# A change to a kernel

A Trainium2 kernel in Tile. Each change is traced through the code before it is run; then its result is given, and at the end why.

## The inputs

From the reference program:

~~~python
kernel_name = 'mk_conv_preact_d2_conv_nchw32_4fd965'
def setup_inputs(seed: int = 0):
    np.random.seed(seed)
    _w = jnp.asarray
    def _rec_inputs():
        import jax
        import jax.numpy as jnp
        _gk = jax.random.key(seed)
        x = -0.00033 + 1 * jax.random.normal(jax.random.fold_in(_gk, 1), (8, 32, 252, 252), jnp.float32)
        return x
    x = _rec_inputs()
    def _L0_conv_setup():
        import jax, jax.numpy as jnp
        import numpy as np
        key = jax.random.key(seed)
        k1, k2 = jax.random.split(key)
        x = jax.random.normal(k1, (8, 32, 252, 252), dtype=jnp.float32)
        weight = jax.random.normal(k2, (32, 32, 5, 5), dtype=jnp.float32)
        return {'x': x, 'weight': weight}
    _L0_conv_all = _L0_conv_setup()
    _L0_conv_in = {k: v for k, v in _L0_conv_all.items() if k in ('weight', )}
    del _L0_conv_all
    def _L1_conv_setup():
        import jax, jax.numpy as jnp
        import numpy as np
        key = jax.random.key(seed)
        k1, k2 = jax.random.split(key)
        x = jax.random.normal(k1, (8, 32, 252, 252), dtype=jnp.float32)
        weight = jax.random.normal(k2, (32, 32, 5, 5), dtype=jnp.float32)
        return {'x': x, 'weight': weight}
    _L1_conv_all = _L1_conv_setup()
    _L1_conv_in = {k: v for k, v in _L1_conv_all.items() if k in ('weight', )}
    del _L1_conv_all
    return {
        "x": x,
        "L0_conv_weight": _L0_conv_in["weight"],
        "L1_conv_weight": _L1_conv_in["weight"],
    }
~~~

## The kernel

This version passes the check below.

~~~python
from contextlib import ExitStack
import concourse.bass as bass
import concourse.tile as tile
from concourse import mybir
from concourse.masks import make_identity
from concourse._compat import with_exitstack
F32 = mybir.dt.float32
BF16 = mybir.dt.bfloat16
AF = mybir.ActivationFunctionType
ALU = mybir.AluOpType
AX = mybir.AxisListType
E = mybir.EngineType
P = 128
Q = 32
EPS = 1e-5
SLOT = 15.3
@with_exitstack
def tile_conv_preact_x2(ctx: ExitStack, tc: tile.TileContext, x: bass.AP, w0: bass.AP, w1: bass.AP, out: bass.AP):
    nc = tc.nc
    B, C, H, W = x.shape
    K = w0.shape[1]
    assert (C, K, H, W) == (32, 5, 252, 252)
    NB = H // 2
    NT = 4
    ROWS = 4 * NT
    NCH = 8
    WIN = (NB + 2, NB + 3)
    WOUT = (NB, NB + 1)
    WMAX = WIN[1]
    NPIX = NB * NB
    PIECE = 1134
    NPIECE = NPIX // PIECE
    NU = 6 * 3 * P
    const = ctx.enter_context(tc.tile_pool(name="const", bufs=1))
    xpool = ctx.enter_context(tc.tile_pool(name="xpool", bufs=2))
    spool = ctx.enter_context(tc.tile_pool(name="spool", bufs=2))
    ypool = ctx.enter_context(tc.tile_pool(name="ypool", bufs=9))
    tpool = ctx.enter_context(tc.tile_pool(name="tpool", bufs=2))
    vpool = ctx.enter_context(tc.tile_pool(name="vpool", bufs=1))
    cpool = ctx.enter_context(tc.tile_pool(name="cpool", bufs=2))
    wpool = ctx.enter_context(tc.tile_pool(name="wpool", bufs=3))
    opool = ctx.enter_context(tc.tile_pool(name="opool", bufs=2))
    small = ctx.enter_context(tc.tile_pool(name="small", bufs=2))
    dram = ctx.enter_context(tc.tile_pool(name="dram", bufs=1, space=bass.MemoryType.DRAM))
    psum = ctx.enter_context(tc.tile_pool(name="psum", bufs=1, space=bass.MemoryType.PSUM))
    V, A, G, T, S = nc.vector, nc.scalar, nc.gpsimd, nc.tensor, nc.sync
    stt = V.scalar_tensor_tensor
    table = []
    def at(t: float, fn, *args, **kw):
        table.append((t, len(table), fn, args, kw))
    m24 = [psum.tile([P, 512], F32, tag=f"m{k}", name=f"m{k}") for k in (2, 4)]
    m13 = psum.tile([P, 2, 512], F32, tag="m13", name="m13")
    sums05 = [psum.tile([P, 512], F32, tag=f"sums{k}", name=f"sums{k}") for k in (0, 5)]
    extra = psum.tile([P, 2, 512], F32, tag="extra", name="extra")
    def open_sums():
        for bank in sums05:
            for q in range(4):
                T.matmul(bank[:, q * P : (q + 1) * P], ident, ident, start=(q == 0), stop=True, skip_group_check=True)
    def quad(cp: int, rp: int) -> slice:
        q = 2 * cp + rp
        return slice(q * Q, (q + 1) * Q)
    quads = [(cp, rp) for cp in range(2) for rp in range(2)]
    halves = [slice(0, 64), slice(64, 128)]
    def runs(rows):
        got = []
        for i, r in enumerate(rows):
            if got and r == got[-1][1] + 2 * got[-1][2]:
                got[-1][2] += 1
            else:
                got.append([i, r, 1])
        return got
    def image_row(r: int) -> int:
        if r < 0:
            return -r if r == -1 else 0
        return {252: 250, 253: 249, 254: 2, 255: 3, 256: 3}.get(r, r)
    xs, xtail = {}, {}
    def load(b: int, c: int, lo: int, n: int):
        if lo == ROWS:
            xtail[b] = small.tile([P, 2, 256], F32, tag="xtail", name=f"xtail_{b}")
        elif lo == 0:
            xs[b, c] = xpool.tile([P, ROWS, 256], F32, tag="xs", name=f"xs_{b}_{c}")
        t = xtail[b] if lo == ROWS else xs[b, c][:, lo : lo + n]
        q0 = c * ROWS + lo
        for cp, rp in quads[: 2 if once(b, c) else 4]:
            rows = [image_row(2 * (q0 + i) - 3 + rp) for i in range(n)]
            for i, r, m in runs(rows):
                S.dma_start(t[quad(cp, rp), i : i + m, 1 - cp : 1 - cp + W], x[b, :, r : r + 2 * m - 1 : 2, :])
    def borders(b: int, c: int, lo: int, n: int):
        t = xtail[b] if lo == ROWS else xs[b, c][:, lo : lo + n]
        G.tensor_copy(t[0:64, :, 0:255:254], t[0:64, :, 2:251:248])
        if once(b, c):
            G.tensor_copy(t[0:64, :, 253:254], t[0:64, :, 251:252])
            G.tensor_copy(t[0:64, :, 255:256], t[0:64, :, 3:4])
        else:
            G.tensor_copy(t[64:128, :, 252:253], t[64:128, :, 250:251])
            G.tensor_copy(t[64:128, :, 254:255], t[64:128, :, 2:3])
    def even_columns(b: int, c: int, lo: int, n: int):
        t = xs[b, c][:, lo : lo + n]
        A.copy(t[64:128, :, 0:256:2], t[0:64, :, 1:256:2])
    def once(b: int, c: int) -> bool:
        return b == 0 and c < 4
    def parts(b: int, c: int):
        if once(b, c):
            return ((0, 10), (10, 6)) if c == 0 else ((0, 2), (2, 14))
        return ((0, ROWS),) + (((ROWS, 2),) if c == NCH - 1 else ())
    ident = const.tile([P, P], F32, tag="ident", name="ident")
    member = const.tile([P, C // 2], F32, tag="member", name="member")
    member2 = const.tile([P, C // 2], F32, tag="member2", name="member2")
    avg = {}
    coef = const.tile([P, 5], F32, tag="coef", name="coef")
    eye = const.tile([P, Q], F32, tag="eye", name="eye")
    resid = const.tile([P, 6, Q], F32, tag="resid", name="resid")
    def matrices():
        avg_yy = const.tile([P, 4, C // 2, 2], F32, tag="avg_yy", name="avg_yy")
        avg_sy = const.tile([P, 4, C // 2, 2], F32, tag="avg_sy", name="avg_sy")
        avg_ss = const.tile([P, C // 2, 8], F32, tag="avg_ss", name="avg_ss")
        V.tensor_reduce(member, ident.rearrange("p (g j) -> p g j", j=8), axis=AX.X, op=ALU.add)
        for q in range(4):
            for e in range(2):
                G.tensor_scalar(avg_sy[:, q, :, e], member, 1.0 / 8, None, ALU.mult)
        for j in range(8):
            G.tensor_scalar(avg_ss[:, :, j], member, 1.0 / 8, None, ALU.mult)
        V.tensor_reduce(member2, ident.rearrange("p (q g e) -> p g q e", q=4, e=2), axis=AX.XY, op=ALU.add)
        for q in range(4):
            for e in range(2):
                G.tensor_scalar(avg_yy[:, q, :, e], member2, 1.0 / 8, None, ALU.mult)
        avg["yy"] = avg_yy.rearrange("p q g e -> p (q g e)")
        avg["sy"] = avg_sy.rearrange("p q g e -> p (q g e)")
        avg["ss"] = avg_ss.rearrange("p g j -> p (g j)")
        for i, v in enumerate((1.0, -3.0, 3.0, 6.0, -1.0)):
            V.memset(coef[:, i : i + 1], v)
    GR = ((0.25, -1 / 6, -1 / 6, 1 / 24, 1 / 24, 0.0), (0.0, -1 / 6, 1 / 6, 1 / 12, -1 / 12, 0.0))
    def residual():
        gr = const.tile([P, 6], F32, tag="gr", name="gr")
        for cp, rp in quads:
            for k in range(6):
                G.memset(gr[quad(cp, rp), k : k + 1], GR[1 - rp][k])
        V.tensor_reduce(eye, ident.rearrange("p (q o) -> p o q", o=Q), axis=AX.X, op=ALU.add)
        for k in range(6):
            V.tensor_scalar(resid[:, k, :], eye, gr[:, k : k + 1], None, ALU.mult)
    stats, norm = {}, {}
    def begin_sums(b: int, l: int):
        n = (NPIECE, 4 * NCH)[l]
        stats[b, l] = (
            small.tile([P, 2, n], F32, tag=f"acc{l}", name=f"acc_{b}_{l}"),
            small.tile([P, 1], F32, tag=f"negk{l}", name=f"negk_{b}_{l}"),
        )
        if l == 1:
            G.memset(stats[b, l][0], 0.0)
    def first_sum(b: int, l: int, i: int, n: int, src, junk, reduce: bool = False):
        if i == 0:
            begin_sums(b, l)
        acc, negk = stats[b, l]
        if reduce:
            V.tensor_reduce(acc[:, 0, i : i + 1], src, axis=AX.X, op=ALU.add)
        else:
            A.activation(junk, src, AF.Identity, accum_out=acc[:, 0, i : i + 1])
        if i == 0:
            A.activation(negk, acc[:, 0, 0:1], AF.Copy, scale=-1.0 / n)
    def second_sum(b: int, l: int, i: int, src, junk):
        acc, negk = stats[b, l]
        A.activation(junk, src, AF.Square, bias=negk, accum_out=acc[:, 1, i : i + 1])
    pieces = {}
    def load_piece(b: int, i: int):
        src = x[b].rearrange("ch h w -> (ch h w)").rearrange("(p n) -> p n", p=P)
        if b == 0:
            t = ypool.tile([P, PIECE], F32, tag="y", name=f"st_{b}_{i}")
        else:
            t = spool.tile([P, PIECE], F32, tag="st", name=f"st_{b}_{i}")
        parts = 3 if (b, i) == (0, NPIECE - 1) else 1
        m = PIECE // parts
        for j in range(parts):
            S.dma_start(t[:, j * m : (j + 1) * m], src[:, i * PIECE + j * m : i * PIECE + (j + 1) * m])
        pieces[b, i] = t
    def piece_sums(b: int, i: int, reduce: bool = False):
        t = pieces.pop((b, i))
        first_sum(b, 0, i, PIECE, t, t, reduce)
        second_sum(b, 0, i, t, t)
    SUMMED = (0, 3, 6, 8, 11)
    OTHERS = tuple(i for i in range(NPIECE) if i not in SUMMED)
    bn = const.tile([P, 3 * len(OTHERS), 6], F32, tag="bn", name="bn")
    bn_sums = const.tile([P, 6], F32, tag="bn_sums", name="bn_sums")
    def first_sums(i: int):
        t = pieces[0, i]
        if i in SUMMED:
            j = SUMMED.index(i)
            junk = vpool.tile([P, PIECE], BF16, tag="junk", name=f"junk_0_{i}")
            first_sum(0, 0, j, PIECE, t, junk)
            second_sum(0, 0, j, t, junk)
        else:
            j, n = OTHERS.index(i), PIECE // 3
            for k in range(3):
                V.bn_stats(bn[:, 3 * j + k, :], t[:, k * n : (k + 1) * n])
    def summed_moments():
        n, f = len(SUMMED) * PIECE, len(SUMMED) / NPIECE
        acc, negk = stats[0, 0]
        tot = tiny("tot", 0, 0, 2)
        V.tensor_reduce(tot, acc[:, :, 0 : len(SUMMED)], axis=AX.X, op=ALU.add)
        mv = bn_sums[:, 0:2]
        V.tensor_scalar(mv, tot, 1.0 / n, None, ALU.mult)
        dk = tiny("dk", 0, 0)
        V.tensor_add(dk, mv[:, 0:1], negk)
        nvar = bn_sums[:, 2:3]
        stt(nvar, dk, dk, mv[:, 1:2], ALU.mult, ALU.subtract)
        V.tensor_scalar(nvar, nvar, f, None, ALU.mult)
        chain[0, 0] = [mv, nvar]
    def other_moments():
        V.bn_aggr(bn_sums[:, 3:5], bn)
    def first_mean():
        f = len(OTHERS) / NPIECE
        mva, nvara = chain[0, 0]
        ba = bn_sums[:, 3:5]
        diff = bn_sums[:, 5:6]
        V.tensor_sub(diff, ba[:, 0:1], mva[:, 0:1])
        mv = tiny("mv", 0, 0, 2)
        stt(mv[:, 0:1], diff, f, mva[:, 0:1], ALU.mult, ALU.add)
        chain[0, 0] = [mv, nvara, diff, ba]
    def first_variance():
        f = len(OTHERS) / NPIECE
        mv, nvara, diff, ba, pm = chain[0, 0]
        sq = tiny("sq", 0, 0)
        stt(sq, diff, -f * (1 - f), diff, ALU.mult, ALU.mult)
        nvar = tiny("nvar", 0, 0)
        stt(nvar, ba[:, 1:2], -f, nvara, ALU.mult, ALU.add)
        V.tensor_add(nvar, nvar, sq)
        chain[0, 0] = [mv, nvar, pm]
    def root_table():
        t = tiny("std", 0, 0)
        A.activation(t, coef[:, 0:1], AF.Sqrt)
    def tiny(name: str, b: int, l: int, n: int = 1):
        return small.tile([P, n], F32, tag=name, name=f"{name}_{b}_{l}")
    chain = {}
    def moments(b: int, l: int):
        acc, negk = stats.pop((b, l))
        tot = tiny("tot", b, l, 2)
        V.tensor_reduce(tot, acc, axis=AX.X, op=ALU.add)
        mv = tiny("mv", b, l, 2)
        V.tensor_scalar(mv, tot, 1.0 / NPIX, None, ALU.mult)
        dk = tiny("dk", b, l)
        V.tensor_add(dk, mv[:, 0:1], negk)
        nvar = tiny("nvar", b, l)
        stt(nvar, dk, dk, mv[:, 1:2], ALU.mult, ALU.subtract)
        chain[b, l] = [mv, nvar]
    def group_mean(b: int, l: int):
        mv = chain[b, l][0]
        pm = extra[:, 1, 509:511]
        T.matmul(pm[:, 0:1], avg[("ss", "yy")[l]], mv[:, 0:1], start=True, stop=True)
        if l == 0:
            T.matmul(pm[:, 1:2], avg["sy"], mv[:, 0:1], start=True, stop=True)
        chain[b, l].append(pm)
    def deviations(b: int, l: int):
        mv, nvar, pm = chain[b, l]
        n = 2 - l
        mean = tiny("mean", b, l, 2)
        V.tensor_copy(mean[:, 0:n], pm[:, 0:n])
        m = tiny(f"means{l}", b, l, 5)
        V.tensor_scalar(m, coef, mean[:, n - 1 : n], None, ALU.mult)
        dev = tiny("dev", b, l)
        V.tensor_sub(dev, mv[:, 0:1], mean[:, 0:1])
        sq = tiny("sq", b, l)
        stt(sq, dev, dev, nvar, ALU.mult, ALU.subtract)
        norm[b, l] = [None, m]
        chain[b, l] = [sq]
    def group_var(b: int, l: int):
        pv = extra[:, 1, 511:512]
        T.matmul(pv, avg[("sy", "yy")[l]], chain[b, l][0], start=True, stop=True)
        chain[b, l] = [pv]
    def variance(b: int, l: int):
        var = tiny("var", b, l)
        V.tensor_scalar(var, chain[b, l][0], EPS, None, ALU.add)
        std = tiny("std", b, l)
        A.activation(std, var, AF.Sqrt)
        chain[b, l] = [var, std]
    def inverse(b: int, l: int):
        var, std = chain.pop((b, l))
        inv = tiny("inv", b, l)
        V.reciprocal(inv, std)
        fix = tiny("fix", b, l)
        V.tensor_mul(fix, inv, inv)
        V.tensor_mul(fix, fix, var)
        V.tensor_scalar(fix, fix, -0.5, 1.5, ALU.mult, ALU.add)
        rstd = tiny(f"rstd{l}", b, l)
        V.tensor_mul(rstd, inv, fix)
        norm[b, l][0] = rstd
    def finish_stats(b: int, l: int, *times):
        for t, fn in zip(times, (moments, group_mean, deviations, group_var, variance, inverse)):
            at(t, fn, b, l)
    udram, uraw, wraw, scaled = {}, {}, {}, {}
    def load_weights(l: int, eng):
        t = ypool.tile([P, K, K, C], F32, tag="y", name=f"wraw{l}")
        for q in range(4):
            eng.dma_start(t[q * Q : (q + 1) * Q], (w0, w1)[l])
        wraw[l] = t
    def fill_blocks(l: int, blocks, v):
        for cp, rp in quads:
            for cq, rq in quads:
                rr = [i for i in range(3) if 0 <= 2 * i - rp + rq < K]
                cc = [i for i in range(3) if 0 <= 2 * i - cp + cq < K]
                a, e = 2 * rr[0] - rp + rq, 2 * cc[0] - cp + cq
                n, m = len(rr), len(cc)
                to = (2 * cq + rq) * Q
                v.tensor_copy(
                    blocks[quad(cp, rp), rr[0] : rr[0] + n, cc[0] : cc[0] + m, to : to + Q],
                    wraw[l][quad(cp, rp), a : a + 2 * n - 1 : 2, e : e + 2 * m - 1 : 2, :],
                )
                yield
    def first_blocks():
        blocks = wraw["b"] = ypool.tile([P, 3, 3, P], F32, tag="y", name="blocks0")
        G.memset(blocks, 0.0)
        for _ in fill_blocks(0, blocks, G):
            pass
    def first_transform():
        blocks = wraw["b"]
        u = uraw[0] = wpool.tile([P, 6, 3, P], F32, tag="u", name="uraw0")
        g2, g1, g0 = (blocks[:, i] for i in range(3))
        A.activation(u[:, 0], g0, AF.Copy, scale=0.25)
        A.copy(u[:, 5], g2)
        t = vpool.tile([P, 2, 3, P], F32, tag="s", name="g_sums")
        V.tensor_add(t[:, 0], g0, g2)
        V.tensor_add(u[:, 1], t[:, 0], g1)
        V.tensor_sub(u[:, 2], g1, t[:, 0])
        stt(t[:, 1], g2, 4.0, g0, ALU.mult, ALU.add)
        stt(u[:, 3], g1, 2.0, t[:, 1], ALU.mult, ALU.add)
        stt(u[:, 4], g1, -2.0, t[:, 1], ALU.mult, ALU.add)
        for k, f in ((2, 1 / 6), (4, 1 / 24), (1, -1 / 6), (3, 1 / 24)):
            A.activation(u[:, k], u[:, k], AF.Copy, scale=f)
    def transform_weights(l: int, v):
        blocks = ypool.tile([P, 3, 3, P], F32, tag="y", name=f"blocks{l}")
        v.memset(blocks, 0.0)
        yield from fill_blocks(l, blocks, v)
        u = wpool.tile([P, 6, 3, P], F32, tag="u", name=f"uraw{l}")
        g2, g1, g0 = (blocks[:, i] for i in range(3))
        for fn, *args in (
            (v.tensor_scalar, u[:, 0], g0, 0.25, None, ALU.mult),
            (v.tensor_copy, u[:, 5], g2),
            (v.tensor_add, u[:, 3], g0, g2),
            (v.tensor_add, u[:, 1], u[:, 3], g1),
            (v.tensor_scalar, u[:, 1], u[:, 1], -1 / 6, None, ALU.mult),
            (v.tensor_sub, u[:, 2], g1, u[:, 3]),
            (v.tensor_scalar, u[:, 2], u[:, 2], 1 / 6, None, ALU.mult),
            (v.tensor_scalar, g2, g2, 4.0, None, ALU.mult),
            (v.tensor_add, g0, g0, g2),
            (v.tensor_scalar, g1, g1, 2.0, None, ALU.mult),
            (v.tensor_add, u[:, 3], g0, g1),
            (v.tensor_scalar, u[:, 3], u[:, 3], 1 / 24, None, ALU.mult),
            (v.tensor_sub, u[:, 4], g0, g1),
            (v.tensor_scalar, u[:, 4], u[:, 4], 1 / 24, None, ALU.mult),
        ):
            fn(*args)
            yield
        uraw[l] = u
        while True:
            yield
    def keep_weights(l: int):
        d = dram.tile([P, NU], F32, tag=f"ud{l}", name=f"ud{l}")
        A.dma_start(d, uraw[l].rearrange("p k c q -> p (k c q)"))
        udram[l] = d
    def fetch_weights(b: int, l: int):
        u = wpool.tile([P, 6, 3, P], F32, tag="u", name=f"u_{b}_{l}")
        S.dma_start(u.rearrange("p k c q -> p (k c q)"), udram[l])
        scaled[b, l] = u
    def add_residual(eng, u, ks):
        for cp, rp in quads:
            to = (2 * (1 - cp) + (1 - rp)) * Q
            dst = u[quad(cp, rp), ks, 1 + cp, to : to + Q]
            eng.tensor_add(dst, dst, resid[quad(cp, rp), ks])
    def scale_weights(b: int, l: int):
        flat = scaled[b, l].rearrange("p k c q -> p (k c q)")
        A.activation(flat, flat, AF.Copy, scale=norm[b, l][0])
    def residual_blocks():
        t = ypool.tile([P, 2, 3, P], F32, tag="y", name="resid24")
        resid24.append(t)
        G.memset(t, 0.0)
        for cp, rp in quads:
            to = (2 * (1 - cp) + (1 - rp)) * Q
            G.tensor_copy(t[quad(cp, rp), :, 1 + cp, to : to + Q], resid[quad(cp, rp), 2:5:2])
    resid24 = []
    pairs = (slice(2, 5, 2), slice(1, 4, 2), slice(0, 6, 5))
    def scale_points(b: int, l: int, ks: slice):
        u, f = scaled[b, l], "p k c q -> p k (c q)"
        A.activation(u[:, ks].rearrange(f), u[:, ks].rearrange(f), AF.Copy, scale=norm[b, l][0])
    def first_weights(ks: slice):
        if (0, 0) not in scaled:
            scaled[0, 0] = wpool.tile([P, 6, 3, P], F32, tag="u", name="u_0_0")
        u, f = scaled[0, 0], "p k c q -> p k (c q)"
        A.activation(u[:, ks].rearrange(f), uraw[0][:, ks].rearrange(f), AF.Copy, scale=norm[0, 0][0])
    def first_point(k: int):
        if (0, 0) not in scaled:
            scaled[0, 0] = wpool.tile([P, 6, 3, P], F32, tag="u", name="u_0_0")
        stt(scaled[0, 0][:, k], uraw[0][:, k], norm[0, 0][0], resid24[0][:, k // 2 - 1], ALU.mult, ALU.add)
    ts = {}
    ytile, ytail = {}, {}
    def transform(t0: float, t1: float, b: int, l: int, c: int):
        wi = WIN[l]
        got = {}
        def source():
            if l == 0:
                nxt = xs[b, c + 1] if c + 1 < NCH else xtail[b]
                return xs[b, c][:, :, 0:256:2], nxt[:, :, 0:256:2]
            return ytile[b, c], ytile[b, c + 1] if c + 1 < NCH else ytail[b]
        def row_pairs(j0: int = 0, j1: int = NT):
            if j0 == 0:
                got["v"] = vpool.tile([P, ROWS, wi], F32, tag="v", name=f"v_{b}_{l}_{c}")
            v, (t, nxt) = got["v"], source()
            r0, r1 = 4 * j0, min(4 * j1, ROWS - 2)
            V.tensor_sub(v[:, r0:r1], t[:, r0 + 2 : r1 + 2], t[:, r0:r1])
            if j1 == NT:
                V.tensor_sub(v[:, r1:ROWS], nxt[:, 0:2], t[:, r1:ROWS])
            got["vt"] = v.rearrange("p (t i) w -> p t i w", i=4)
        def row_quads(j0: int = 0, j1: int = NT):
            if j0 == 0:
                got["u1"] = vpool.tile([P, NT, wi], F32, tag="u1", name=f"u1_{b}_{l}_{c}")
                got["u2"] = vpool.tile([P, NT, wi], F32, tag="u2", name=f"u2_{b}_{l}_{c}")
            u1, u2, (t, nxt) = got["u1"], got["u2"], source()
            r0, k1 = 4 * j0, min(j1, NT - 1)
            stt(u1[:, j0:j1], t[:, r0 + 1 : 4 * j1 : 4], -4.0, t[:, r0 + 3 : 4 * j1 : 4], ALU.mult, ALU.add)
            stt(u2[:, j0:k1], t[:, r0 + 2 : 4 * k1 : 4], -4.0, t[:, r0 + 4 : 4 * k1 + 1 : 4], ALU.mult, ALU.add)
            if j1 == NT:
                stt(u2[:, k1], t[:, ROWS - 2], -4.0, nxt[:, 0], ALU.mult, ALU.add)
        def point2(j0: int = 0, j1: int = NT):
            if j0 == 0:
                t = tpool.tile([P, 2, NT, wi], F32, tag="t24", bufs=1, name=f"t24_{b}_{l}_{c}")
                ts[b, l, c] = {0: t}
            V.tensor_sub(ts[b, l, c][0][:, 0, j0:j1], got["u2"][:, j0:j1], got["u1"][:, j0:j1])
        def point4(j0: int = 0, j1: int = NT):
            vt = got["vt"][:, j0:j1]
            stt(ts[b, l, c][0][:, 1, j0:j1], vt[:, :, 1], -2.0, vt[:, :, 2], ALU.mult, ALU.add)
        def point3():
            if (b, l, c) != order[0]:
                ts[b, l, c][1] = tpool.tile([P, 2, NT, wi], F32, tag="t13", name=f"t13_{b}_{l}_{c}")
            stt(ts[b, l, c][1][:, 1], got["vt"][:, :, 1], 2.0, got["vt"][:, :, 2], ALU.mult, ALU.add)
        def point1():
            if (b, l, c) == order[0]:
                ts[b, l, c][1] = tpool.tile([P, 2, NT, wi], F32, tag="t13", name=f"t13_{b}_{l}_{c}")
            stt(ts[b, l, c][1][:, 0], got["u2"], norm[b, l][1][:, 3:4], got["u1"], ALU.add, ALU.add)
        def points05():
            t = tpool.tile([P, NT, 2, wi], F32, tag="t05", name=f"t05_{b}_{l}_{c}")
            stt(t, got["vt"][:, :, 0:2], -4.0, got["vt"][:, :, 2:4], ALU.mult, ALU.add)
            ts[b, l, c][2] = t
        if (b, l, c) == order[0]:
            at(t0 - 33.3, row_quads, 0, 2)
            at(t0 - 31, point2, 0, 2)
            for fn in (row_pairs, point4):
                at(t0, fn, 0, 2)
            for fn in (row_quads, point2, row_pairs, point4):
                at(t0 + 0.2, fn, 2, 4)
            at(t0 + 4.9, point1)
            at(t0 + 5.5, point3)
            at(t0 + 6.2, points05)
        else:
            for dt, fn in ((0, row_pairs), (2, row_quads), (3.6, point2), (4.2, point4), (4.9, point3), (5.5, point1)):
                at(t0 + dt, fn)
            at(t1, points05)
    def conv(b: int, l: int, c: int, t0: float, t1: float, t2: float = 0.0, j0: int = 0, j1: int = NT, m05=None, later: float = 10.2):
        wo = WOUT[l]
        nt = j1 - j0
        n = nt * wo
        f = nt / NT
        first = (b, l, c) == order[0]
        got = {}
        def tiles(k: int):
            return (1 if (l, c, k) == (0, 0, 0) else 0), (nt - 1 if (c, j1, k) == (NCH - 1, NT, 5) else nt)
        def product(k: int, i: int, i0: int = 0, i1: int = nt):
            i0, i1 = max(i0, tiles(k)[0]), min(i1, tiles(k)[1])
            which, e = {2: (0, 0), 4: (0, 1), 1: (1, 0), 3: (1, 1), 0: (2, 0), 5: (2, 1)}[k]
            add = which == 2 and m05 is None
            ps = (m24[e], m13[:, e], sums05[e] if add else m05 and m05[e])[which]
            u, t = scaled[b, l], ts[b, l, c][which]
            rhs = t[:, :, e] if which == 2 else t[:, e]
            dst = ps[:, 0:n].rearrange("p (t w) -> p t w", t=nt)[:, i0:i1]
            T.matmul(
                dst, u[:, k, 2 - i, :], rhs[:, j0 + i0 : j0 + i1, i : i + wo],
                start=(i == 0 and not add), stop=(i == 2), skip_group_check=add,
            )
        def rows(a):
            return a.rearrange("p (t w) -> p t w", t=nt)
        def yrow(i: int):
            cols = slice(1, 1 + wo) if l == 0 else slice(0, wo)
            return got["y"][:, i : 4 * nt : 4, cols]
        def total(i: int):
            return {"accum_out": stats[b, 1][0][:, 0, 4 * c + i : 4 * c + i + 1]} if l == 0 else {}
        def evacuate(e: int):
            if e == 0:
                got["d"] = cpool.tile([P, 2, n], F32, tag="d", name=f"d_{b}_{l}_{c}_{j0}")
            m = norm[b, l][1]
            A.activation(got["d"][:, e], m24[e][:, 0:n], AF.Identity, bias=m[:, (1, 0)[e] : (2, 1)[e]])
        def sums():
            got["s"] = vpool.tile([P, 2, n], F32, tag="s", name=f"s_{b}_{l}_{c}_{j0}")
            V.tensor_add(got["s"], m13[:, :, 0:n], got["d"])
        def differences():
            V.tensor_sub(got["d"], m13[:, :, 0:n], got["d"])
        def inner():
            s, d = got["s"], got["d"]
            got["y"] = ypool.tile([P, 4 * nt, (WMAX, wo)[l]], F32, tag="y", name=f"y_{b}_{l}_{c}_{j0}")
            if l == 0:
                ytile[b, c] = got["y"]
                if c == 0:
                    begin_sums(b, 1)
            stt(yrow(1), rows(d[:, 1]), 2.0, rows(d[:, 0]), ALU.mult, ALU.add, **total(1))
            stt(yrow(2), rows(s[:, 1]), 4.0, rows(s[:, 0]), ALU.mult, ALU.add, **total(2))
        def parts05():
            s, d = got["s"], got["d"]
            to = (s[:, 0], d[:, 0]) if m05 else [a[:, 0:n] for a in sums05]
            V.tensor_add(to[0], s[:, 0], s[:, 1])
            stt(to[1], d[:, 1], 8.0, d[:, 0], ALU.mult, ALU.add)
        def outer(e: int):
            t = slice(*tiles(5 * e))
            dst, bias = yrow(3 * e)[:, t], norm[b, l][1][:, 2 + e : 3 + e]
            if m05:
                part = got[("s", "d")[e]][:, 0]
                stt(dst, rows(m05[e][:, 0:n])[:, t], bias, rows(part)[:, t], ALU.add, ALU.add, **total(3 * e))
            else:
                A.activation(dst, rows(sums05[e][:, 0:n])[:, t], AF.Identity, bias=bias, **total(3 * e))
        step = 2.55 * f
        for i, k in enumerate((2, 4, 1, 3)):
            for h in range(3):
                if first and i < 2:
                    for j in (0, 2):
                        at(t0 + 1.3 * i + step * j / 2 + 0.1 * h, product, k, h, j, j + 2)
                else:
                    at(t0 + step * (i + h / 3), product, k, h)
        for i, k in enumerate((0, 5)):
            for h in range(3):
                at((t1 - 2 * step if m05 else t1 + later) + step * (i + h / 3), product, k, h)
        at(t0 + (5.15 if first else 3.5 * f), evacuate, 0)
        at(t0 + 6.2 * f, evacuate, 1)
        at(t0 + 10.25 * f, sums)
        at(t0 + 11.4 * f, differences)
        at(t0 + 12.6 * f, inner)
        if m05:
            at(t0 + 13.9 * f, parts05)
            at(t1, outer, 0)
            at(t1, outer, 1)
        else:
            at(t1 + 1.5, parts05)
            at(t1 + later + 2.6, outer, 0)
            at(t2 + 0.05, outer, 1)
        if nt < NT:
            store_half(t1, b, c, j0 // 2, got)
        elif l == 0:
            keep(t1, t1 + 2 if m05 else t2 + 0.7, b, c, got)
        else:
            store(t2 + 0.7, b, c, got)
    def keep(t1: float, t2: float, b: int, c: int, got):
        def shift():
            acc, negk = stats[b, 1]
            A.activation(negk, acc[:, 0, 1:2], AF.Copy, scale=-1.0 / (NT * NB))
        def squares(i: int, j: slice, e: slice):
            acc, negk = stats[b, 1]
            src = got["y"].rearrange("p (j e) w -> p j e w", e=4)[:, j, e, 1 : 1 + NB]
            junk = vpool.tile([P, 2 * NT * NB], BF16, tag="junk", name=f"junk_{b}_{c}_{i}")
            n = (j.stop - j.start) * len(range(4)[e])
            dst = junk[:, 0 : n * NB].rearrange("p (j e w) -> p j e w", e=len(range(4)[e]), w=NB)
            at_ = 4 * c + i
            A.activation(dst, src, AF.Square, bias=negk, accum_out=acc[:, 1, at_ : at_ + 1])
        def reflect():
            lo, hi = (1 if c == 0 else 0), (ROWS - 1 if c == NCH - 1 else ROWS)
            y, copy, r = got["y"], A.copy, slice(lo, hi)
            copy(y[:, r, 0:1], y[:, r, 1:2])
            copy(y[0:64, r, NB + 1 : NB + 2], y[0:64, r, NB : NB + 1])
            copy(y[64:128, r, NB + 1 : NB + 2], y[64:128, r, NB - 1 : NB])
            copy(y[:, r, NB + 2 : NB + 3], y[:, r, 2:3])
            if c == 0:
                copy(y[:, 0, :], y[:, 1, :])
                t = ytail[b] = small.tile([P, 2, WMAX], F32, tag="ytail", name=f"ytail_{b}")
                copy(t, y[:, 2:4, :])
            if c == NCH - 1:
                for cp in range(2):
                    copy(y[quad(cp, 0), ROWS - 1, :], y[quad(cp, 0), ROWS - 2, :])
                    copy(y[quad(cp, 1), ROWS - 1, :], y[quad(cp, 1), ROWS - 3, :])
        if c == 0:
            at(t1 - 0.5, shift)
        at(t1 + (13.5 if t2 > t1 + 10 else 0.5), squares, 0, slice(0, NT), slice(1, 3))
        if 0 < c < NCH - 1:
            at(t2, squares, 1, slice(0, NT), slice(0, 4, 3))
        else:
            at(t2, squares, 1, slice(1 if c == 0 else 0, NT), slice(0, 1))
            at(t2, squares, 2, slice(0, NT if c == 0 else NT - 1), slice(3, 4))
        at(t2 + 1.2, reflect)
    def send_rows(b: int, c: int, h: int, s: int, got):
        o = got["o"]
        for rp in range(2):
            r = 2 * (c * ROWS + 8 * h + 4 * s) - 1 + rp
            use = [i for i in range(4) if 0 <= r + 2 * i < H]
            if not use:
                continue
            i, m = use[0], len(use)
            q = 2 * s + rp
            S.dma_start(
                out[b, :, r + 2 * i : r + 2 * i + 2 * m - 1 : 2, :], o[q * Q : (q + 1) * Q, i : i + m, 1 : 1 + W]
            )
    def store(t0: float, b: int, c: int, got):
        def interleave(h: int):
            o = got["o", h] = opool.tile([P, 4, 2 * WOUT[1]], F32, tag="o", name=f"o_{b}_{c}_{h}")
            for s in range(2):
                r, m = 8 * h + 4 * s, (3 if (c, h, s) == (NCH - 1, 1, 1) else 4)
                for cp in range(2):
                    A.copy(o[halves[s], 0:m, cp::2], got["y"][halves[cp], r : r + m, :])
        def send(h: int):
            got["o"] = got.pop(("o", h))
            for s in range(2):
                send_rows(b, c, h, s, got)
        at(t0, interleave, 0)
        at(t0 + 2.7, send, 0)
        at(t0 + 5.6, interleave, 1)
        at(t0 + 8.3, send, 1)
    def store_half(t0: float, b: int, c: int, h: int, got):
        def interleave(s: int, rows: slice, engines):
            if (s, rows.start) == (0, 1):
                got["o"] = opool.tile([P, 4, 2 * WOUT[1]], F32, tag="o", name=f"o_{b}_{c}_{h}")
            for cp in range(2):
                dst, src = got["o"][halves[s], rows, cp::2], got["y"][halves[cp], 4 * s : 4 * s + 4][:, rows]
                eng = engines[cp]
                (eng.copy if eng is A else eng.tensor_copy)(dst, src)
        for s in range(2):
            at(t0 - 0.2, interleave, s, slice(1, 3), (A, A))
            at(t0 + 1.4, interleave, s, slice(0, 1) if h and s else slice(0, 4, 3), (A, V) if h else (A, A))
            at(t0 + 1.4, send_rows, b, c, h, s, got)
    order = [(0, 0, c) for c in range(NCH)]
    for k in range((B - 1) * NCH):
        order += [(1 + k // NCH, 0, k % NCH), (k // NCH, 1, k % NCH)]
    order += [(B - 1, 1, c) for c in range(NCH)]
    for n in ((0, 1, 0), (B - 2, 1, NCH - 2)):
        i = order.index(n)
        order[i : i + 2] = order[i + 1], n
    inputs = [(b, c) for b in range(B) for c in range(NCH)]
    def begin(i: int) -> float:
        return i * SLOT - (5.1 if i > 1 else 0)
    t0 = -100.0
    at(t0, load_weights, 0, A)
    at(t0, make_identity, nc, ident)
    at(t0 + 0.1, matrices)
    at(t0 + 0.2, root_table)
    for i in range(7):
        at(t0, load_piece, 0, i)
    at(t0 + 4, first_blocks)
    for i in range(NPIECE):
        at(t0 + 5 + 1.5 * i, first_sums, i)
        if i + 7 < NPIECE:
            at(t0 + 5.1 + 1.5 * i, load_piece, 0, i + 7)
    at(t0 + 14, first_transform)
    at(t0 + 18, residual)
    head = [(inputs[i], part) for i in range(3) for part in parts(*inputs[i])]
    for i, (n, part) in enumerate(head):
        at(t0 + 26 + i / 10, load, *n, *part)
        at(t0 + (29.5, 60, 60, 70, 70.1, 75)[i], borders, *n, *part)
        at(t0 + (30.2, 62, 62.1, 71, 71.1, 100 + 8.5)[i], even_columns, *n, *part)
        if i == 3:
            at(t0 + 26 + i / 10, load_weights, 1, S)
    def warm(n: int, src):
        for _ in range(n):
            T.matmul(m13[:, 0, 0:P], ident, src[:, 0:P], start=True, stop=True)
    at(t0 + 25, open_sums)
    at(t0 + 26, lambda: warm(9, pieces[0, 12]))
    at(t0 + 27.5, other_moments)
    at(t0 + 24, summed_moments)
    at(t0 + 29, first_mean)
    at(t0 + 29.5, group_mean, 0, 0)
    at(t0 + 30, first_variance)
    at(t0 + 30, warm, 3, ident)
    at(t0 + 30.5, deviations, 0, 0)
    at(t0 + 31.5, group_var, 0, 0)
    at(t0 + 32, warm, 6, ident)
    at(t0 + 32.5, variance, 0, 0)
    at(t0 + 33.5, inverse, 0, 0)
    transform(t0 + 64, 0.0, *order[0])
    at(t0 + 19, residual_blocks)
    at(t0 + 63.7, first_point, 2)
    at(t0 + 63.9, first_point, 4)
    for i, ks in enumerate(pairs[1:]):
        at(t0 + 65 + i / 10, first_weights, ks)
        at(t0 + 68.95 + i / 10, lambda ks=ks: add_residual(V, scaled[0, 0], ks))
    at(1.0, keep_weights, 0)
    steps = transform_weights(1, G)
    for i in range(32):
        at(begin(i // 5) + 8.0, next, steps)
    at(begin(8), keep_weights, 1)
    for i, (b, l, c) in enumerate(order):
        t0, t1, t2 = (begin(i + j) for j in range(3))
        if i == 0:
            conv(b, l, c, t0, t1, m05=(extra[:, 0], extra[:, 1]))
        elif i + 1 == len(order):
            conv(b, l, c, t0, t0 + 12.75, 0.0, 0, 2, m05=(extra[:, 0], extra[:, 1]))
            conv(b, l, c, t0 + 12.75, t0 + 20.4, 0.0, 2, 4, m05=sums05)
        elif i + 2 == len(order):
            conv(b, l, c, t0, t1, t1 + 10.3, later=5.1)
        else:
            conv(b, l, c, t0, t1, t2)
        if i + 1 < len(order):
            transform(t0 + (1.6 if i < 2 else 2.9), t1 + 0.2, *order[i + 1])
            nb, nl, ncx = order[i + 1]
            k = inputs.index((nb, ncx)) + 2
            if nl == 0 and 2 < k < len(inputs):
                for part in parts(*inputs[k]):
                    at(t0 + 4.0, load, *inputs[k], *part)
                    at(t1 + 0.2, borders, *inputs[k], *part)
                    if once(*inputs[k]):
                        at(t1 + (0.3 if part[0] == 0 else 8.5), even_columns, *inputs[k], *part)
        if l == 0 and b + 1 < B:
            wide = 1 if b == 0 else 2
            if c == 0:
                for j in range(2):
                    at(begin(i - 1 if b else i) + 1.0, load_piece, b + 1, j)
            if c < NPIECE // 2:
                for j in range(2):
                    p = 2 * c + j
                    t = (t1 if wide == 2 and j else t0) + (7.0 + 2.7 * j if wide == 1 else 9.0)
                    at(t, piece_sums, b + 1, p)
                    if p + 2 < NPIECE:
                        at(t + 2.6, load_piece, b + 1, p + 2)
            if c == 2:
                at(t0 + 14, fetch_weights, b + 1, 0)
            if c == NCH - 1:
                finish_stats(b + 1, 0, *(t0 + t for t in (1.55, 5.05, 5.15, 7.6, 7.65, 7.7)))
                for j, ks in enumerate(pairs):
                    at(t0 + (10.5, 11.5, 12)[j], scale_points, b + 1, 0, ks)
                    at(t0 + (11.3, 12.3, 13)[j], lambda b=b, ks=ks: add_residual(G, scaled[b + 1, 0], ks))
        if l == 0 and c == NCH - 1:
            at(t2 + 0.1, fetch_weights, b, 1)
            finish_stats(b, 1, *(t2 + t for t in (2.89, 5.05, 5.15, 7.6, 7.65, 8.2)))
            for j, ks in enumerate(pairs):
                at(t2 + (9.1, 10.1, 13.6)[j], scale_points, b, 1, ks)
                at(t2 + (10.0, 12.0, 14.5)[j], lambda b=b, ks=ks: add_residual(G, scaled[b, 1], ks))
    with tc.manual_schedule(engines={E.PE, E.DVE, E.Activation, E.Pool, E.SP}):
        for _, _, fn, args, kw in sorted(table, key=lambda e: e[:2]):
            fn(*args, **kw)
_OUTS = [((8, 32, 252, 252), "float32")]
def kernel(**inputs):
    import numpy as _np
    import concourse.bacc as _bacc
    import concourse.tile as _tile
    from concourse import mybir as _mybir
    from concourse.bass_utils import run_bass_kernel_spmd as _run
    laid = {
        "x": _np.ascontiguousarray(inputs["x"]),
        "L0_conv_weight": _np.ascontiguousarray(_np.transpose(inputs["L0_conv_weight"], (1, 2, 3, 0))),
        "L1_conv_weight": _np.ascontiguousarray(_np.transpose(inputs["L1_conv_weight"], (1, 2, 3, 0))),
    }
    nc = _bacc.Bacc("TRN2", target_bir_lowering=False, num_devices=1)
    arrays, args = {}, []
    for name, a in laid.items():
        arrays[f"in_{name}_dram"] = a
        args.append(nc.dram_tensor(f"in_{name}_dram", a.shape, _mybir.dt.from_np(a.dtype), kind="ExternalInput").ap())
    for i, (shape, dtype) in enumerate(_OUTS):
        dt = _mybir.dt.from_np(_np.dtype(dtype))
        args.append(nc.dram_tensor(f"out_{i}_dram", shape, dt, kind="ExternalOutput").ap())
    with _tile.TileContext(nc) as tc:
        tile_conv_preact_x2(tc, *args)
    r = _run(nc, [arrays], core_ids=[0])
    got = tuple(r.results[0][f"out_{i}_dram"] for i in range(len(_OUTS)))
    return got[0]
~~~

## The check

Each version is built for the chip and then run in the instruction-level simulator with its race detector on. The run must end, and the outputs must be finite and agree with the reference within bounds. A version can fail by a data race, a semaphore race, a deadlock, NaN or inf, wrong values, a read of memory that it has not written, or a refusal by the build. The simulator fills memory that was never written with NaN and refuses most reads of bytes that still belong to an earlier tile. Tile gives a tile its slot at its first write; tiles of one tag take their slots in the order in which the code first writes them, while other ready work may be reordered; a deadlock over slots is found when the kernel is built.

## Change 1, to the kernel above

~~~diff
--- before.py
+++ after.py
@@ -49,11 +49,11 @@
     def at(t: float, fn, *args, **kw):
         table.append((t, len(table), fn, args, kw))
     m24 = [psum.tile([P, 512], F32, tag=f"m{k}", name=f"m{k}") for k in (2, 4)]
-    m13 = psum.tile([P, 2, 512], F32, tag="m13", name="m13")
+    pairs13 = psum.tile([P, 2, 512], F32, tag="pairs", name="pairs")
     sums05 = [psum.tile([P, 512], F32, tag=f"sums{k}", name=f"sums{k}") for k in (0, 5)]
     extra = psum.tile([P, 2, 512], F32, tag="extra", name="extra")
     def open_sums():
-        for bank in sums05:
+        for bank in sums05 + [pairs13[:, e] for e in range(2)]:
             for q in range(4):
                 T.matmul(bank[:, q * P : (q + 1) * P], ident, ident, start=(q == 0), stop=True, skip_group_check=True)
     def quad(cp: int, rp: int) -> slice:
@@ -107,7 +107,7 @@
     member = const.tile([P, C // 2], F32, tag="member", name="member")
     member2 = const.tile([P, C // 2], F32, tag="member2", name="member2")
     avg = {}
-    coef = const.tile([P, 5], F32, tag="coef", name="coef")
+    coef = const.tile([P, 2], F32, tag="coef", name="coef")
     eye = const.tile([P, Q], F32, tag="eye", name="eye")
     resid = const.tile([P, 6, Q], F32, tag="resid", name="resid")
     def matrices():
@@ -127,7 +127,7 @@
         avg["yy"] = avg_yy.rearrange("p q g e -> p (q g e)")
         avg["sy"] = avg_sy.rearrange("p q g e -> p (q g e)")
         avg["ss"] = avg_ss.rearrange("p g j -> p (g j)")
-        for i, v in enumerate((1.0, -3.0, 3.0, 6.0, -1.0)):
+        for i, v in enumerate((1.0, 6.0)):
             V.memset(coef[:, i : i + 1], v)
     GR = ((0.25, -1 / 6, -1 / 6, 1 / 24, 1 / 24, 0.0), (0.0, -1 / 6, 1 / 6, 1 / 12, -1 / 12, 0.0))
     def residual():
@@ -253,7 +253,7 @@
         n = 2 - l
         mean = tiny("mean", b, l, 2)
         V.tensor_copy(mean[:, 0:n], pm[:, 0:n])
-        m = tiny(f"means{l}", b, l, 5)
+        m = tiny(f"means{l}", b, l, 2)
         V.tensor_scalar(m, coef, mean[:, n - 1 : n], None, ALU.mult)
         dev = tiny("dev", b, l)
         V.tensor_sub(dev, mv[:, 0:1], mean[:, 0:1])
@@ -315,7 +315,7 @@
         g2, g1, g0 = (blocks[:, i] for i in range(3))
         A.activation(u[:, 0], g0, AF.Copy, scale=0.25)
         A.copy(u[:, 5], g2)
-        t = vpool.tile([P, 2, 3, P], F32, tag="s", name="g_sums")
+        t = cpool.tile([P, 2, 3, P], F32, tag="sd", name="g_sums")
         V.tensor_add(t[:, 0], g0, g2)
         V.tensor_add(u[:, 1], t[:, 0], g1)
         V.tensor_sub(u[:, 2], g1, t[:, 0])
@@ -432,7 +432,7 @@
         def point1():
             if (b, l, c) == order[0]:
                 ts[b, l, c][1] = tpool.tile([P, 2, NT, wi], F32, tag="t13", name=f"t13_{b}_{l}_{c}")
-            stt(ts[b, l, c][1][:, 0], got["u2"], norm[b, l][1][:, 3:4], got["u1"], ALU.add, ALU.add)
+            stt(ts[b, l, c][1][:, 0], got["u2"], norm[b, l][1][:, 1:2], got["u1"], ALU.add, ALU.add)
         def points05():
             t = tpool.tile([P, NT, 2, wi], F32, tag="t05", name=f"t05_{b}_{l}_{c}")
             stt(t, got["vt"][:, :, 0:2], -4.0, got["vt"][:, :, 2:4], ALU.mult, ALU.add)
@@ -463,8 +463,8 @@
         def product(k: int, i: int, i0: int = 0, i1: int = nt):
             i0, i1 = max(i0, tiles(k)[0]), min(i1, tiles(k)[1])
             which, e = {2: (0, 0), 4: (0, 1), 1: (1, 0), 3: (1, 1), 0: (2, 0), 5: (2, 1)}[k]
-            add = which == 2 and m05 is None
-            ps = (m24[e], m13[:, e], sums05[e] if add else m05 and m05[e])[which]
+            add = which == 1 or (which == 2 and m05 is None)
+            ps = (m24[e], pairs13[:, e], (m05 or sums05)[e])[which]
             u, t = scaled[b, l], ts[b, l, c][which]
             rhs = t[:, :, e] if which == 2 else t[:, e]
             dst = ps[:, 0:n].rearrange("p (t w) -> p t w", t=nt)[:, i0:i1]
@@ -479,38 +479,41 @@
             return got["y"][:, i : 4 * nt : 4, cols]
         def total(i: int):
             return {"accum_out": stats[b, 1][0][:, 0, 4 * c + i : 4 * c + i + 1]} if l == 0 else {}
+        def seed(e: int):
+            src, dst = m24[e][:, 0:n], pairs13[:, e, 0:n]
+            if e == 0:
+                A.activation(dst, src, AF.Identity, bias=norm[b, l][1][:, 0:1])
+            else:
+                A.copy(dst, src)
         def evacuate(e: int):
             if e == 0:
-                got["d"] = cpool.tile([P, 2, n], F32, tag="d", name=f"d_{b}_{l}_{c}_{j0}")
-            m = norm[b, l][1]
-            A.activation(got["d"][:, e], m24[e][:, 0:n], AF.Identity, bias=m[:, (1, 0)[e] : (2, 1)[e]])
-        def sums():
-            got["s"] = vpool.tile([P, 2, n], F32, tag="s", name=f"s_{b}_{l}_{c}_{j0}")
-            V.tensor_add(got["s"], m13[:, :, 0:n], got["d"])
-        def differences():
-            V.tensor_sub(got["d"], m13[:, :, 0:n], got["d"])
+                got["sd"] = cpool.tile([P, 3, n], F32, tag="sd", name=f"sd_{b}_{l}_{c}_{j0}")
+            A.copy(got["sd"][:, 1 + e], m24[e][:, 0:n])
+        def first_pair():
+            A.copy(got["sd"][:, 0], pairs13[:, 0, 0:n])
         def inner():
-            s, d = got["s"], got["d"]
+            sd, s1 = got["sd"], rows(pairs13[:, 1, 0:n])
+            s0, d0, d1 = (rows(sd[:, i]) for i in range(3))
+            stt(sd[:, 1:3], sd[:, 1:3], -2.0, pairs13[:, :, 0:n], ALU.mult, ALU.add)
             got["y"] = ypool.tile([P, 4 * nt, (WMAX, wo)[l]], F32, tag="y", name=f"y_{b}_{l}_{c}_{j0}")
             if l == 0:
                 ytile[b, c] = got["y"]
                 if c == 0:
                     begin_sums(b, 1)
-            stt(yrow(1), rows(d[:, 1]), 2.0, rows(d[:, 0]), ALU.mult, ALU.add, **total(1))
-            stt(yrow(2), rows(s[:, 1]), 4.0, rows(s[:, 0]), ALU.mult, ALU.add, **total(2))
+            stt(yrow(2), s1, 4.0, s0, ALU.mult, ALU.add, **total(2))
+            stt(yrow(1), d1, 2.0, d0, ALU.mult, ALU.add, **total(1))
         def parts05():
-            s, d = got["s"], got["d"]
-            to = (s[:, 0], d[:, 0]) if m05 else [a[:, 0:n] for a in sums05]
-            V.tensor_add(to[0], s[:, 0], s[:, 1])
-            stt(to[1], d[:, 1], 8.0, d[:, 0], ALU.mult, ALU.add)
+            sd, s1 = got["sd"], pairs13[:, 1, 0:n]
+            to = (sd[:, 0], sd[:, 1]) if m05 else [a[:, 0:n] for a in sums05]
+            V.tensor_add(to[0], s1, sd[:, 0])
+            stt(to[1], sd[:, 2], 8.0, sd[:, 1], ALU.mult, ALU.add)
         def outer(e: int):
             t = slice(*tiles(5 * e))
-            dst, bias = yrow(3 * e)[:, t], norm[b, l][1][:, 2 + e : 3 + e]
+            dst = yrow(3 * e)[:, t]
             if m05:
-                part = got[("s", "d")[e]][:, 0]
-                stt(dst, rows(m05[e][:, 0:n])[:, t], bias, rows(part)[:, t], ALU.add, ALU.add, **total(3 * e))
+                stt(dst, rows(m05[e][:, 0:n])[:, t], 0.0, rows(got["sd"][:, e])[:, t], ALU.add, ALU.add, **total(3 * e))
             else:
-                A.activation(dst, rows(sums05[e][:, 0:n])[:, t], AF.Identity, bias=bias, **total(3 * e))
+                A.activation(dst, rows(sums05[e][:, 0:n])[:, t], AF.Copy, **total(3 * e))
         step = 2.55 * f
         for i, k in enumerate((2, 4, 1, 3)):
             for h in range(3):
@@ -522,13 +525,14 @@
         for i, k in enumerate((0, 5)):
             for h in range(3):
                 at((t1 - 2 * step if m05 else t1 + later) + step * (i + h / 3), product, k, h)
-        at(t0 + (5.15 if first else 3.5 * f), evacuate, 0)
-        at(t0 + 6.2 * f, evacuate, 1)
-        at(t0 + 10.25 * f, sums)
-        at(t0 + 11.4 * f, differences)
-        at(t0 + 12.6 * f, inner)
+        for e in range(2):
+            t = t0 + (5.1 * f if e else 3.9 if first else 2.6 * f)
+            at(t, seed, e)
+            at(t + 0.1, evacuate, e)
+        at(t0 + 7.7 * f, first_pair)
+        at(t0 + 10.2 * f, inner)
         if m05:
-            at(t0 + 13.9 * f, parts05)
+            at(t0 + 12.9 * f, parts05)
             at(t1, outer, 0)
             at(t1, outer, 1)
         else:
@@ -540,7 +544,7 @@
         elif l == 0:
             keep(t1, t1 + 2 if m05 else t2 + 0.7, b, c, got)
         else:
-            store(t2 + 0.7, b, c, got)
+            store(t1 + 1.5 if m05 else t2 + 0.7, b, c, got)
     def keep(t1: float, t2: float, b: int, c: int, got):
         def shift():
             acc, negk = stats[b, 1]
@@ -576,7 +580,7 @@
         else:
             at(t2, squares, 1, slice(1 if c == 0 else 0, NT), slice(0, 1))
             at(t2, squares, 2, slice(0, NT if c == 0 else NT - 1), slice(3, 4))
-        at(t2 + 1.2, reflect)
+        at(t2 + (1.2 if t2 < t1 + 10 else 7.8), reflect)
     def send_rows(b: int, c: int, h: int, s: int, got):
         o = got["o"]
         for rp in range(2):
@@ -590,20 +594,20 @@
                 out[b, :, r + 2 * i : r + 2 * i + 2 * m - 1 : 2, :], o[q * Q : (q + 1) * Q, i : i + m, 1 : 1 + W]
             )
     def store(t0: float, b: int, c: int, got):
-        def interleave(h: int):
-            o = got["o", h] = opool.tile([P, 4, 2 * WOUT[1]], F32, tag="o", name=f"o_{b}_{c}_{h}")
-            for s in range(2):
-                r, m = 8 * h + 4 * s, (3 if (c, h, s) == (NCH - 1, 1, 1) else 4)
-                for cp in range(2):
-                    A.copy(o[halves[s], 0:m, cp::2], got["y"][halves[cp], r : r + m, :])
+        def interleave(h: int, s: int):
+            if s == 0:
+                got["o", h] = opool.tile([P, 4, 2 * WOUT[1]], F32, tag="o", name=f"o_{b}_{c}_{h}")
+            r, m = 8 * h + 4 * s, (3 if (c, h, s) == (NCH - 1, 1, 1) else 4)
+            for cp in range(2):
+                A.copy(got["o", h][halves[s], 0:m, cp::2], got["y"][halves[cp], r : r + m, :])
         def send(h: int):
             got["o"] = got.pop(("o", h))
             for s in range(2):
                 send_rows(b, c, h, s, got)
-        at(t0, interleave, 0)
-        at(t0 + 2.7, send, 0)
-        at(t0 + 5.6, interleave, 1)
-        at(t0 + 8.3, send, 1)
+        for i, t in enumerate((0, 3.3, 5.8, 7.8)):
+            at(t0 + t, interleave, i // 2, i % 2)
+        at(t0 + 4.6, send, 0)
+        at(t0 + 9.1, send, 1)
     def store_half(t0: float, b: int, c: int, h: int, got):
         def interleave(s: int, rows: slice, engines):
             if (s, rows.start) == (0, 1):
@@ -624,8 +628,9 @@
         i = order.index(n)
         order[i : i + 2] = order[i + 1], n
     inputs = [(b, c) for b in range(B) for c in range(NCH)]
+    at_once = (0, order.index((0, 1, 0)), order.index((B - 2, 1, NCH - 3)))
     def begin(i: int) -> float:
-        return i * SLOT - (5.1 if i > 1 else 0)
+        return i * SLOT + sum(5.1 if i == j + 1 else 0.0 for j in at_once[1:]) - (5.1 if i > 1 else 0.0)
     t0 = -100.0
     at(t0, load_weights, 0, A)
     at(t0, make_identity, nc, ident)
@@ -649,7 +654,7 @@
             at(t0 + 26 + i / 10, load_weights, 1, S)
     def warm(n: int, src):
         for _ in range(n):
-            T.matmul(m13[:, 0, 0:P], ident, src[:, 0:P], start=True, stop=True)
+            T.matmul(m24[0][:, 0:P], ident, src[:, 0:P], start=True, stop=True)
     at(t0 + 25, open_sums)
     at(t0 + 26, lambda: warm(9, pieces[0, 12]))
     at(t0 + 27.5, other_moments)
@@ -677,7 +682,7 @@
     at(begin(8), keep_weights, 1)
     for i, (b, l, c) in enumerate(order):
         t0, t1, t2 = (begin(i + j) for j in range(3))
-        if i == 0:
+        if i in at_once:
             conv(b, l, c, t0, t1, m05=(extra[:, 0], extra[:, 1]))
         elif i + 1 == len(order):
             conv(b, l, c, t0, t0 + 12.75, 0.0, 0, 2, m05=(extra[:, 0], extra[:, 1]))
@@ -704,23 +709,23 @@
             if c < NPIECE // 2:
                 for j in range(2):
                     p = 2 * c + j
-                    t = (t1 if wide == 2 and j else t0) + (7.0 + 2.7 * j if wide == 1 else 9.0)
+                    t = (t1 if wide == 2 and j else t0) + (8.6 + 2.5 * j if wide == 1 else 9.8)
                     at(t, piece_sums, b + 1, p)
                     if p + 2 < NPIECE:
                         at(t + 2.6, load_piece, b + 1, p + 2)
             if c == 2:
                 at(t0 + 14, fetch_weights, b + 1, 0)
             if c == NCH - 1:
-                finish_stats(b + 1, 0, *(t0 + t for t in (1.55, 5.05, 5.15, 7.6, 7.65, 7.7)))
+                finish_stats(b + 1, 0, *(t0 + t for t in (1.55, 2.54, 2.88, 5.04, 5.15, 5.9)))
                 for j, ks in enumerate(pairs):
-                    at(t0 + (10.5, 11.5, 12)[j], scale_points, b + 1, 0, ks)
-                    at(t0 + (11.3, 12.3, 13)[j], lambda b=b, ks=ks: add_residual(G, scaled[b + 1, 0], ks))
+                    at(t0 + (8.5, 9.4, 10.3)[j], scale_points, b + 1, 0, ks)
+                    at(t0 + (9.4, 11.3, 13)[j], lambda b=b, ks=ks: add_residual(G, scaled[b + 1, 0], ks))
         if l == 0 and c == NCH - 1:
             at(t2 + 0.1, fetch_weights, b, 1)
-            finish_stats(b, 1, *(t2 + t for t in (2.89, 5.05, 5.15, 7.6, 7.65, 8.2)))
+            finish_stats(b, 1, *(t2 + t for t in (2.89, 4.2, 4.3, 6.7, 6.8, 7.5)))
             for j, ks in enumerate(pairs):
-                at(t2 + (9.1, 10.1, 13.6)[j], scale_points, b, 1, ks)
-                at(t2 + (10.0, 12.0, 14.5)[j], lambda b=b, ks=ks: add_residual(G, scaled[b, 1], ks))
+                at(t2 + (8.5, 9.6, 13.6)[j], scale_points, b, 1, ks)
+                at(t2 + (9.4, 11.4, 14.5)[j], lambda b=b, ks=ks: add_residual(G, scaled[b, 1], ks))
     with tc.manual_schedule(engines={E.PE, E.DVE, E.Activation, E.Pool, E.SP}):
         for _, _, fn, args, kw in sorted(table, key=lambda e: e[:2]):
             fn(*args, **kw)
~~~

### Trace

1. The diff, in order.
- `m13` becomes `pairs13` (tag `pairs`, still two banks), and `open_sums` now covers it.
- `coef` and `means{l}` shrink from 5 columns to 2; `point1` reads column 1.
- `g_sums` moves from `vpool` tag `s` to `cpool` tag `sd`.
- `product` accumulates points 1 and 3 without `start`. `seed`, `evacuate`, `first_pair`, `inner`, `parts05` and `outer` are new or rewritten, most with new times.
- `store` is split in four, `reflect` comes later, `at_once` and `begin` change, `warm` moves to `m24[0]`, and the statistics and piece times move.

2. Algebra. In the old code the coefficients 1, -3, 3, 6 end as +mean on every output row; row 3 for example gets -8+3+6. In the new code `seed(0)` puts m2+mean in bank 0 and `seed(1)` puts m4 in bank 1, and the products add m1 and m3. So s0=m1+m2+mean and s1=m3+m4. `stt(sd[:, 1:3], sd[:, 1:3], -2.0, pairs13[:, :, 0:n], ...)` gives d0=m1-m2+mean and d1=m3-m4. Then 4·s1+s0, 2·d1+d0, s0+s1 and 8·d1+d0 each carry exactly +mean, so dropping the bias in `outer` agrees. `point1` needs 6·mean, which is column 1 of `(1.0, 6.0)`. `root_table` reads column 0, still 1.

3. Do products without `start` add onto a ScalarE seed? The Trainium skill's PSUM page says ScalarE writes leave `has_written` alone, and a matmul without `first_mm` adds only where the bit is set. `open_sums` runs at -75 on both banks: q=0 clears and sets columns 0-127, and q=1..3 set 128-511, with M=128 covering all quadrants. Could anything later clear them? The old `warm` wrote this bank with `start=True`; it now writes `m24[0]`, where point 2 starts afresh. `start=(i == 0 and not add)` is False for which==1. The bits stay set through the last half-conv.

4. Emission order in a normal conv. Point 2 ends at 1.7, seed 0 is at 2.6, point 1 starts at 5.1. Point 4 ends at 4.25, seed 1 is at 5.1, point 3 starts at 7.65. Point 1 ends at 6.8 and `first_pair` is at 7.7; point 3 ends at 9.35 and `inner` is at 10.2.
First conv: point 2's last part is at 2.75 with seed 0 at 3.9, and point 4's last is at 4.05 with seed 1 at 5.1.
Half conv, step 1.275: 0.85/1.3/2.55, 2.125/2.55/3.825, 3.4/3.85, 4.675/5.1. All are in order.

5. Does the next seed overwrite s1 before `parts05` reads it? `parts05` is at t1+1.5 and seed 1 at t1+5.1. For conv 126 against the first half of 127, seed 0 is at 1.3, ahead of 1.5, but it writes bank 0 while `parts05` reads bank 1 and `sd[:, 0]`. Seed 1 is at 2.55, after the read.

6. Legality and names. Each `stt` or `tensor_add` has one PSUM input at most. `seed` goes from PSUM to PSUM on ScalarE in fp32. `sd[:, 0]` is written by `first_pair`, 1 and 2 by `evacuate`, all before `inner`. `(m05 or sums05)[e]` serves the tuple and the list. `AF.Copy` with `accum_out` is a new pairing; the skill lists an accumulator output for ACTIVATE generally and names no exception for Copy.
Space, before padding: old `d` 2×4064 plus `s` 4064 is 12192 bytes; new `sd` 2×6096 is 12192.

7. `at_once`. After the swap the order is 8:(1,0,0), 9:(1,0,1), 10:(0,1,0), 11:(0,1,1), and (6,1,5) is 115. begin(10)=147.9, begin(11)=168.3, begin(12)=178.5. Conv 10's four points run 147.9-158.1, conv 9's deferred pair 158.1-163.2, conv 10's own pair 163.2-168.3 in `extra`. Its `points05` is at 148.1, before use. Conv 9's `outer(1)` is at 168.35 and conv 11's `parts05` at 180, so `sums05` is not shared too early.

8. Could `group_mean`, with `start=True` in `extra[:, 1]`, clear bits inside conv 10's point 5? Statistics near it fall at begin(7)+2.54 and +5.04 (104.5, 107.0) and begin(9)+4.2 and +6.7 (136.8, 139.3). Conv 115's pair runs 1769.7-1774.8; the neighbouring statistics hang on convs 102 and 117, the latter at begin(119). Columns: l=1 uses 508, below 509. No overlap either way.

9. Slots of tag `y` (9), with `inner` now allocating at 10.2 and store's last copy at +7.8.
- Conv 9: `row_quads` for (0,1,0) at begin(9)+4.9 frees y(0,0), leaving 7+1, and the new one is the ninth.
- Conv 10: y(0,2..7), two of image 1, new: 9.
- Conv 11: the same 8, new, and conv 10's own would be 10. Store 10 starts at 169.8 and ends copying at 177.6; `inner` is at 178.5. Nine.
- Middle, l=1 conv: 8 plus new; the previous l=1 tile's copies end at begin(i)+8.5, before 10.2.
- Conv 116: y(6,6..7), y(7,0..5), new; conv 115's copies end at 1784.1 against 1785. Nine. Conv 119: 7+1+1.

10. Other slots. `sd`: last read at t1+1.5, next first write at t1+2.7 or later. `o`: for conv 126, h0 lives 11-15.6 and h1 16.8-20.1; conv 127's live 12.55-14.15 and 20.2-21.8; never over two. The conv 11 load on SP at 172.3 waits for `row_quads` at 173.2, which waits for no SP work behind it. `t24` for conv 12 is at 174.8, after conv 11's last read at 172.6.

11. Retimed work. `inverse` at 5.9 or 7.5 precedes `scale_points` at 8.5, and each residual follows its scale. `deviations` at 2.88 or 4.3 precedes `point1` at 8.4. Piece 13 is summed before `moments`. `reflect` at begin(i+2)+8.5 precedes the layer-1 transform by many slots; `squares` reads only columns 1-126 and skips the copied rows.

12. Weighing. No fault was found. The riskiest new access is point 1's accumulation onto the ScalarE seed in `pairs13`, closed by `for bank in sums05 + [pairs13[:, e] for e in range(2)]:` together with the moved `warm`. Next is the nine-slot count at conv 11, closed by `store(t1 + 1.5 if m05 else ...)`. Small doubt remains over Copy with an accumulator. The forecast is a pass.

Verdict before the run: it passes the check (chance of passing: 88 in 100).

### Result

The version passed the check.

## Why change 1 passed

A near version deadlocked:

~~~text
DeadlockException: Deadlock detected!
Tile y_7_0_6_0_9373 (needed by I-9374, InstTensorScalarPtr from kernel.py::503) is waiting for a slot of tag 'y' of pool 'ypool' (bufs=9); all of that tag's slots are held by y_6_0_6_0_8217, y_6_0_7_0_8386, y_6_1_5_0_9317, y_7_0_0_0_8569, y_7_0_1_0_8717, y_7_0_2_0_8847, y_7_0_3_0_8977, y_7_0_4_0_9107, y_7_0_5_0_9251.
If the tiles on a line above must be live at the same time, raise bufs= for their tag or give some of them another tag.
  line 752, in kernel: with _tile.TileContext(nc) as tc:
~~~

From that version to this one:

~~~diff
--- before.py
+++ after.py
@@ -629,5 +629,5 @@
         order[i : i + 2] = order[i + 1], n
     inputs = [(b, c) for b in range(B) for c in range(NCH)]
-    at_once = (0, order.index((0, 1, 0)))
+    at_once = (0, order.index((0, 1, 0)), order.index((B - 2, 1, NCH - 3)))
     def begin(i: int) -> float:
         return i * SLOT + sum(5.1 if i == j + 1 else 0.0 for j in at_once[1:]) - (5.1 if i > 1 else 0.0)
~~~

The place most likely to break is the nine-slot tag `y` at order index 116, (7,0,6). The end swap puts (7,0,7) next, so the transform emitted there reads no layer-1 source and frees no `y` tile. Before `inner`, eight tiles stay live: y(6,0,6), y(6,0,7) and y(7,0,0..5). The new tile takes the ninth slot, so y(6,1,5) must already be stored.

`order.index((B - 2, 1, NCH - 3))` is index 115. It gives that conv `m05`, so `store(t1 + 1.5 if m05 else t2 + 0.7, ...)` ends its copies at 1774.8 + 1.5 + 7.8 = 1784.1, ahead of `inner` at 1785.0.

Without the entry, index 116 begins at 1769.7, its `inner` stands at 1779.9, and y(6,1,5)'s copies start only at 1785.7. The message lists exactly those eight tiles plus y_6_1_5 as holders while y_7_0_6 waits. It does not print which queued instruction closes the cycle. The rule comes from the message: tiles live together must fit `bufs=9`. The near version gives no program, so nothing reaches a chip.

The trace in hindsight. Step 9 decided it: "conv 115's copies end at 1784.1 against 1785" is the exact margin that the near version lacks. For the slot count, step 12 names only conv 11, while the near version fails at index 116.

Step 10 is false in "next first write at t1+2.7 or later". After conv 126 the half conv evacuates at 2.6 × 0.5 + 0.1 = 1.4, before `parts05` at 1.5. It is harmless because `cpool` has two slots.

The doubt over `AF.Copy` with `accum_out` is settled for the build and simulator only; a chip is not run.

To carry over. When a change moves a store or reorders passes over a pool with every slot in use, count the live tiles at each allocation, above all where a swapped order lets a step allocate without freeing one.
